# A change to a kernel

A Trainium2 kernel in Tile for eight cores. Each change is traced through the code before it is run; then its result is given, and at the end why.

## The inputs

From the reference program:

~~~python
kernel_name = 'mk_vit_tower_d1_tok_img2048_r4_07efa1'
~~~

The reference program's inputs, by name, type and shape, before any split over the cores:

~~~text
x: bfloat16 [16, 192, 64, 2]
L0_tok_log_dt: bfloat16 [192]
L0_tok_B_ri: bfloat16 [192, 64, 2]
L0_tok_inv_A_real: bfloat16 [192, 64]
L0_tok_A_imag: bfloat16 [192, 64]
L0_attn_W_in: bfloat16 [2048, 512]
L0_attn_conv_w: bfloat16 [1024, 1024]
L0_attn_W_x: bfloat16 [160, 1024]
L0_attn_W_dt: bfloat16 [1024, 128]
L0_attn_b_dt: bfloat16 [1024]
L0_attn_D: bfloat16 [1024]
L0_attn_W_out: bfloat16 [512, 1024]
L0_ffn_W_gate: bfloat16 [16, 512]
L0_ffn_W_qkv: bfloat16 [1536, 512]
~~~

## The kernel

This version passes the check below. Parts that the changes do not touch are left out, as marked.

~~~python
import math
import ml_dtypes
import numpy as np
import concourse.bass as bass
import concourse.tile as tile
from concourse import mybir
F32 = mybir.dt.float32
BF = mybir.dt.bfloat16
U32 = mybir.dt.uint32
AF = mybir.ActivationFunctionType
OP = mybir.AluOpType
AX = mybir.AxisListType
NB = 16
NT = 3
HD = 32
MAGIC = 12582912.0
TWO_PI = 6.2831845
BIG = -1.0e30
SCALE = 1.0 / math.sqrt(32.0)
GROUP = [list(range(8))]
K_ID, K_NID, K_COL, K_DEL, K_IOTA, K_OFF, K_SH, K_CO, K_J1, K_END = 0, 128, 256, 260, 292, 308, 436, 632, 824, 848
def input_shard_spec():
    return {
        "L0_attn_conv_w": (("core_a", "core_b", "hbm"), None),
        "L0_attn_D": (("core_a", "core_b", "hbm"),),
        "L0_attn_W_out": (None, ("core_a", "core_b", "hbm")),
    }
def _ramp():
    c = np.zeros((98, 1024), np.float32)
    for g in range(3):
        for j in range(8):
            c[32 * g + j, j * 128:(j + 1) * 128] = np.arange(128)
    c[96, :] = 1.0
    return c.astype(ml_dtypes.bfloat16)
def _constants():
    c = np.zeros((128, K_END), np.float32)
    c[:, K_ID:K_ID + 128] = np.eye(128)
    c[:, K_NID:K_NID + 128] = -np.eye(128)
    c[:64, K_COL] = -1.0
    c[64:, K_COL] = 1.0
    for hj in range(4):
        for hg in range(4):
            for q in range(8):
                c[hj * 32 + hg * 8 + q, K_DEL + hg * 8 + q] = 1.0
    c[:, K_IOTA:K_IOTA + 16] = np.arange(16)
    c[96, K_OFF:K_OFF + 64] = 0.25
    c[97, K_OFF + 64:K_OFF + 128] = 0.25
    for t in range(1, 3):
        o = K_SH + 98 * (t - 1)
        for g in range(3):
            for j in range(8):
                c[32 * g + 8 * t + j, o + 32 * g + j] = 1.0
        c[96, o + 96] = c[97, o + 97] = 1.0
    for g in range(3):
        for j in range(24):
            for s in range(2):
                for m in range(4):
                    c[32 * g + j, K_CO + s * 96 + j * 4 + m] = 128 * m
            c[32 * g + j, K_J1 + j] = 1.0
    c[96, K_CO:K_CO + 96] = 1.0
    c[97, K_CO + 96:K_CO + 192] = 1.0
    return c.astype(ml_dtypes.bfloat16)
def _masks():
    m = np.zeros((128, 388), np.float32)
    for hj in range(4):
        for h in range(2):
            for r in range(32):
                x = 32 * h + r
                m[32 * hj + r, 64 * h:64 * h + x] = BIG
                m[32 * hj + r, 128 + 64 * h + x + 1:192 + 64 * h] = BIG
                m[32 * hj + r, 256 + 64 * h + x] = 1.0
        for g in range(4):
            m[32 * hj + g, 384 + g] = 1.0
    return m.astype(ml_dtypes.bfloat16)
class Op:
    __slots__ = ("eng", "fn", "deps", "banks", "prio", "tab", "left", "end", "start", "who", "lag", "stage", "name", "rank")
class Plan:
    ENGINES = ("pe", "act", "dve", "pool", "sp", "net")
    def __init__(self, nbanks):
        self.ops, self.writer, self.readers, self.nbanks = [], {}, {}, nbanks
        self.level = 0
        self.stage = ""
        self.avail = {}
        self.users = {}
        self.last_of = {}
    def op(self, eng, fn, r="", w="", tab=None, lag=0.0, after=()):
        o = Op()
        o.eng = eng if isinstance(eng, dict) else dict([eng])
        o.fn, o.tab, o.lag, o.stage = fn, tab, lag, self.stage
        o.prio = self.level
        o.left, o.end, o.start, o.who, o.rank = 0, None, 0.0, None, 0.0
        o.name = w
        deps, rs, ws = set(after), r.split(), w.split()
        for k in rs + ws:
            if k in self.writer:
                deps.add(self.writer[k])
        for k in ws:
            deps.update(self.readers.get(k, ()))
        for k in ws:
            self.writer[k] = o
            self.readers[k] = []
        for k in rs:
            if k not in ws:
                self.readers.setdefault(k, []).append(o)
        o.left = max([self.avail.get(k, 0.0) for k in rs + ws] + [0.0])
        o.deps = deps
        o.banks = [k for k in dict.fromkeys(rs + ws) if k[0] == "@"]
        for b in o.banks:
            self.users.setdefault(b, []).append(o)
        self.ops.append(o)
        return o
    @staticmethod
    def hop(a, b):
        if a == b:
            return {"pe": 0.0, "dve": 0.11, "act": 0.06, "pool": 0.03}.get(a, 0.0)
        return 0.2 if a == "pe" or b == "pe" else 0.15
    def ranks(self):
        for o in reversed(self.ops):
            o.rank += min(o.eng.values()) + o.lag
            for d in o.deps:
                d.rank = max(d.rank, o.rank + 0.15)
    def order(self, quota, windows, rounds):
        self.ranks()
        for o in self.ops:
            o.rank -= o.prio
        best, chains = None, {o: o.rank for o in self.ops}
        for window in windows:
            for o in self.ops:
                o.rank = chains[o]
            for n in range(rounds):
                plan = self.forward(quota, window)
                if plan is None:
                    break
                total = max(o.end + o.lag for o in self.ops)
                print("TOTAL", window, n, total)
                if best is None or total < best[0]:
                    best = (total, plan[0], plan[1], [(o, o.who, o.start, o.end) for o in plan[0]])
                self.backward()
        for o, who, start, end in best[3]:
            o.who, o.start, o.end = who, start, end
        return best[1], best[2]
    def backward(self):
        left = {o: 0 for o in self.ops}
        for o in self.ops:
            for d in o.deps:
                left[d] += 1
        at, free = dict.fromkeys(self.ops, 0.0), dict.fromkeys(self.ENGINES, 0.0)
        ready = [o for o in self.ops if not left[o]]
        while ready:
            first = min(max(at[o], free[o.who]) for o in ready)
            o = max((o for o in ready if max(at[o], free[o.who]) <= first + 0.1), key=lambda o: o.end)
            done = max(at[o], free[o.who]) + o.end - o.start
            free[o.who], o.rank = done, done
            ready.remove(o)
            for d in o.deps:
                at[d] = max(at[d], done + d.lag + self.hop(d.who, o.who))
                left[d] -= 1
                if not left[d]:
                    ready.append(d)
    def forward(self, quota, window):
        for o in self.ops:
            o.end = None
        free = dict.fromkeys(self.ENGINES, 0.0)
        table = "exp"
        bank_free = [0.0] * self.nbanks
        owner, pending = {}, {b: len(u) for b, u in self.users.items()}
        live = {}
        rest, out = list(self.ops), []
        while rest:
            ready = []
            for o in rest:
                if any(d.end is None for d in o.deps):
                    continue
                new = [b for b in o.banks if b not in owner]
                if new:
                    idle = sorted(t for t in bank_free if t is not None)
                    if len(idle) < len(new) or live.get(o.stage, 0) + len(new) > quota.get(o.stage, self.nbanks):
                        continue
                best = None
                for who, cost in o.eng.items():
                    start = max(free[who], o.left)
                    for d in o.deps:
                        start = max(start, d.end + d.lag + self.hop(d.who, who))
                    if new:
                        start = max(start, idle[len(new) - 1] + 0.05)
                    extra = 1.3 if who == "act" and o.tab and o.tab != table else 0.0
                    key = start + (0.0 if "SET" in o.name else extra) + 1.3 * (cost - min(o.eng.values()))
                    if best is None or key < best[0]:
                        best = (key, o, who, start + extra, cost, new)
                ready.append(best)
            if not ready:
                return None
            first = min(ready, key=lambda c: c[0])
            _, o, who, start, cost, new = max((c for c in ready if c[2] == first[2] and c[0] <= first[0] + window), key=lambda c: c[1].rank)
            for b in new:
                i = min((t, n) for n, t in enumerate(bank_free) if t is not None)[1]
                owner[b], bank_free[i] = i, None
                live[o.stage] = live.get(o.stage, 0) + 1
            o.start, o.end, o.who = start, start + cost, who
            free[who] = o.end
            if who == "act" and o.tab:
                table = o.tab
            for b in o.banks:
                pending[b] -= 1
                if not pending[b]:
                    bank_free[owner[b]] = max(u.end for u in self.users[b]) + 0.2
                    live[self.users[b][0].stage] -= 1
            rest.remove(o)
            out.append(o)
        return out, owner
def c_act(n):
    return 0.055 + n * 0.000833
def c_dve(n, x=1):
    return 0.065 + n * 0.00105 / x
def c_pe(count, n):
    return count * max(n / 1950.0 + 0.001, 0.03)
def kernel(tc, ins, outs):
    nc = tc.nc
    out = outs[0]
    pe, act, dve, pool, sp = nc.tensor, nc.scalar, nc.vector, nc.gpsimd, nc.sync
    ET = mybir.EngineType
    SYNC = mybir.DependencyInfo(mybir.DependencyClass.Sync, mybir.DependencyReason.DATA)
    wz_done = []
    cst_d = nc.inline_tensor(_constants(), name="cst_tab")
    rmp_d = nc.inline_tensor(_ramp(), name="rmp_tab")
    msk_d = nc.inline_tensor(_masks(), name="msk_tab")
    pid = sp.partition_id()
    gid = pool.partition_id()
    P1, G1 = bass.ds(pid, 1), bass.ds(gid, 1)
    with (
        tc.sbuf_pool(name="w", bufs=1) as wp,
        tc.psum_pool(name="ps", bufs=1) as psp,
    ):
        def sb(shape, dt, name, tag=None):
            return wp.tile(shape, dt, name=name, tag=tag) if tag else wp.tile(shape, dt, name=name)
        wzT = sb([128, 8, 4, 128], BF, "wzT")
        wcT = sb([128, 8, 4, 128], BF, "wcT")
        woT = sb([128, 8, 512], BF, "woT")
        wkv = sb([128, 8, 4, 2, 64], BF, "wkv")
        wq = sb([128, 8, 4, 64], BF, "wq")
        xr = [sb([128, 512], BF, f"xr{t}") for t in range(NT)]
        hr = [sb([128, 512], BF, f"hr{t}") for t in range(NT)]
        ev = [sb([128, 8, 512], BF, f"ev{t}") for t in range(NT - 1)]
        evh = [sb([128, 8, 256], BF, f"evh{h}") for h in range(2)]
        shared = [wzT[:], wcT[:], woT[:], wkv[:], wq[:]] + [x[:] for x in xr + hr + ev + evh]
        pl = sb([24, 1], BF, "pl")
        pm = sb([24, 64], BF, "pm")
        pa = sb([24, 64], BF, "pa")
        pbi = sb([24, 64, 2], BF, "pbi")
        cst = sb([128, K_END], BF, "cst")
        lph = sb([98, 128], BF, "lph")
        lmg = sb([56, 128], BF, "lmg")
        convN = sb([128, 1024], BF, "convN", tag="slot3")
        win = sb([128, 8, 512], BF, "win", tag="slot1")
        dbc = sb([128, 128], BF, "dbc")
        wzN = sb([128, 512], BF, "wzN")
        woN = sb([128, 4, 128], BF, "woN")
        wqN = sb([128, 512], BF, "wqN")
        wvN = sb([64, 512], BF, "wvN")
        wgN = sb([16, 512], BF, "wgN")
        mk = sb([128, 388], BF, "mk")
        rmp = sb([98, 1024], BF, "rmp", tag="slot2")
        lphs = [lph, sb([98, 128], BF, "lph_1"), sb([98, 128], BF, "lph_2")]
        lmgs = [lmg, sb([56, 128], BF, "lmg_1"), sb([56, 128], BF, "lmg_2")]
        xc = [sb([128, 128], BF, f"xc{t}") for t in range(NT)]
        act.dma_start(out=cst[:], in_=cst_d[:, :])
        act.dma_start(out=rmp[:], in_=rmp_d[:, :])
        xv = ins["x"].rearrange("c (t j p) n r -> p t c j (n r)", t=3, j=8)
        def load_x(eng, one, t):
            eng.dma_start(out=xc[t][:], in_=xv[one, t].rearrange("o c j f -> (o c) j f"))
        sp.dma_start(out=pl[:], in_=ins["L0_tok_log_dt"].rearrange("(j p o) -> p j o", p=8, o=1)[P1].rearrange("a j o -> (a j) o"))
        sp.dma_start(out=pm[:], in_=ins["L0_tok_A_imag"].rearrange("(j p) n -> p j n", p=8)[P1].rearrange("a j n -> (a j) n"))
        sp.dma_start(out=pa[:], in_=ins["L0_tok_inv_A_real"].rearrange("(j p) n -> p j n", p=8)[P1].rearrange("a j n -> (a j) n"))
        pool.dma_start(out=pbi[:], in_=ins["L0_tok_B_ri"].rearrange("(j p) n r -> p j n r", p=8)[G1].rearrange("a j n r -> (a j) n r"))
        load_x(sp, P1, 0)
        wrows = ins["L0_attn_W_in"].rearrange("(r p) f -> r p f", p=128)
        sp.dma_start(out=wzN[:], in_=wrows[bass.ds(pid + 8, 1)].rearrange("o p f -> (o p) f"))
        sp.dma_start(out=convN[:], in_=ins["L0_attn_conv_w"][:, :])
        ones = sb([128, 512], BF, "ones")
        dve.memset(ones[:], 1.0)
        nhalf = sb([128, 1], F32, "nhalf")
        dve.memset(nhalf[:], -0.5)
        dve.memset(lph[:], 0.0)
        dve.memset(lmg[:], 0.0)
        winv = ins["L0_attn_W_in"][0:1024, :].rearrange("(a p) f -> p a f", p=128)
        qv = ins["L0_ffn_W_qkv"].rearrange("(s r p) f -> r s p f", s=3, r=8)
        ident = cst[:, K_ID:K_ID + 128]
        delta = cst[:, K_DEL:K_DEL + 32]
        iota = sb([128, 16], F32, "iota")
        plan = Plan(7)
        op = plan.op
        plan.avail.update({
            "cst": 3.0, "pl": 3.4, "pm": 3.8, "pa": 4.0, "pbi": 4.5, "xc0": 4.6, "lph": 1.0, "lmg": 1.0,
            "rmp": 3.6, "wzN": 5.4, "convN": 6.4})
        banks = {}
        def T(k):
            return banks[k]
        def named(name, shape, dt=F32):
            t = sb(shape, dt, name)
            return t
        cc_box = []
        def gather(dst, src, sem, pattern="R p f -> S p R f"):
            return cc_box[0].remote_dma_broadcast_einops(dst, src, remote_sem=cc_box[0].sems[sem], repeat=pattern)
        def send(items, sem, r, w, us, swap=False):
            def fn(e):
                tot = 0
                for dst, src, pat in items:
                    if swap:
                        tot += cc_box[0].remote_dma_broadcast_einops(dst, src, remote_sem=cc_box[0].sems[sem], rearrange=pat, sizes={"b": 2, "j": 8})
                    else:
                        tot += gather(dst, src, sem, pat)
                cc_box[0].wait_inc(cc_box[0].sems[sem], tot, acquire=[a for a, _, _ in items_full])
            items_full = [(d, s, p) for d, s, p in items]
            op(("pool", 0.12 * len(items)), fn, r, w + "_sent order")
            op(("net", us), None, w + "_sent", w, lag=1.0)
        ALL = "R p f -> S p R f"
        def any_(n, x=1):
            return {"act": c_act(n), "dve": c_dve(n, x)}
        def copy(e, dst, src):
            if e is act:
                return act.activation(dst, src, AF.Copy)
            return e.tensor_copy(dst, src)
        plan.stage, plan.level = "tok", 0
        dtv, ea = named("dtv", [24, 1]), named("ea", [24, 64])
        op(("act", 0.1), lambda e: act.activation(dtv[:], pl[:], AF.Exp), "pl", "dtv", tab="exp")
        def load(dst, src, name, kb, after="", eng="act"):
            def fn(e):
                d = e.dma_start(out=dst, in_=src)
                if e is sp:
                    tc.add_manual_dep(d.ins, wz_done[0].ins.name, SYNC, reason="the first exchange goes first")
            op((eng, 0.06 if eng == "act" else 0.4), fn, after, name + "_go")
            op(("net", kb / 340.0), None, name + "_go", name, lag=1.4)
        op(("act", 0.15), lambda e: act.activation(ea[:], pa[:], AF.Exp), "pa", "ea", tab="exp")
        load(win[:, 0:4], winv[:, 0:4], "win0", 512, "ea")
        load(win[:, 4:8], winv[:, 4:8], "win1", 512, "win0_go")
        ti0, ki, ti, lam = named("ti0", [24, 64]), named("ki", [24, 64]), named("ti", [24, 64]), named("lam", [24, 64])
        op(("dve", 0.16), lambda e: dve.tensor_scalar(ti0[:], pm[:], dtv[:], 1.0 / (2.0 * math.pi), OP.mult, OP.mult), "pm dtv", "ti0")
        op(("dve", 0.13), lambda e: dve.tensor_scalar(ki[:], ti0[:], MAGIC, -MAGIC, OP.add, OP.add), "ti0", "ki")
        op(("dve", 0.13), lambda e: dve.tensor_tensor(ti[:], ti0[:], ki[:], OP.subtract), "ti0 ki", "ti")
        op(("pool", 0.1), lambda e: pool.tensor_copy(lph[96:98, :], cst[96:98, K_OFF:K_OFF + 128]), "cst", "lph")
        def pieces(eng, src, dst, n, nm, dn, cp, sub):
            cur, ck = src[:], nm
            e_ = {"dve": dve, "pool": pool}[eng]
            for g in range(n):
                G = slice(32 * g, 32 * g + 24)
                op((eng, cp), lambda e, G=G, cur=cur: e_.tensor_copy(dst[G].rearrange("p (d n) -> p d n", d=2), cur.unsqueeze(1).to_broadcast([24, 2, 64])), ck, f"{dn}{g}")
                if g < n - 1:
                    N = slice(32 * g + 32, 32 * g + 56)
                    r = named(f"{nm}r{g}", [128, 64])
                    op((eng, sub), lambda e, r=r, cur=cur, G=G, N=N: e_.tensor_tensor(r[N], cur, dst[G, 0:64], OP.subtract), f"{ck} {dn}{g}", f"{nm}r{g}")
                    cur, ck = r[N], f"{nm}r{g}"
        pieces("dve", ti, lph, 3, "ti", "lph", 0.17, 0.135)
        op(("pool", 0.2), lambda e: pool.tensor_tensor(lam[:], ea[:], dtv[:].to_broadcast([24, 64]), OP.mult), "ea dtv", "lam")
        pieces("pool", lam, lmg, 2, "lam", "lmg", 0.25, 0.2)
        LPHS = {0: "lph lph0 lph1 lph2", 1: "lph_1", 2: "lph_2"}
        LMGS = {0: "lmg lmg0 lmg1", 1: "lmg_1", 2: "lmg_2"}
        def shift(t):
            def fn(e):
                sh = cst[0:98, K_SH + 98 * (t - 1):K_SH + 98 * t]
                pe.matmul(T(f"@sh{t}")[0:98, 0:128], lhsT=sh, rhs=lph[:], start=True, stop=True)
                pe.matmul(T(f"@sh{t}")[0:56, 128:256], lhsT=sh[0:56, 0:56], rhs=lmg[:], start=True, stop=True)
            op(("pe", 0.15), fn, f"{LPHS[0]} {LMGS[0]} cst me eaT mg00 mg01", f"@sh{t}")
            op({"dve": 0.2, "act": 0.16}, lambda e: copy(e, lphs[t][:], T(f"@sh{t}")[0:98, 0:128]), f"@sh{t}", f"lph_{t}")
            op({"dve": 0.2, "act": 0.16}, lambda e: copy(e, lmgs[t][:], T(f"@sh{t}")[0:56, 128:256]), f"@sh{t}", f"lmg_{t}")
        mg, sn, e2 = {}, {}, {}
        for t in range(NT):
            for hf in range(2):
                mg[t, hf] = sb([128, 512], BF, f"mg{t}{hf}")
                sn[t, hf] = sb([128, 512], BF, f"sn{t}{hf}")
                e2[t, hf] = sb([128, 4, 128], BF, f"e2{t}{hf}")
        nident = cst[:, K_NID:K_NID + 128]
        def phase(t):
            for hf in range(2):
                k = f"{t}{hf}"
                rm = rmp[:, hf * 512:hf * 512 + 512]
                op(("pe", 0.23), lambda e, rm=rm, k=k: pe.matmul(T("@u" + k)[:], lhsT=lphs[t][:], rhs=rm, start=True, stop=True), f"{LPHS[t]} rmp", "@u" + k)
                kk = sb([128, 512], BF, f"kk{k}", tag="kk" + k[1])
                op(("dve", 0.605), lambda e, kk=kk, k=k: dve.tensor_scalar(kk[:], T("@u" + k)[:], MAGIC, -MAGIC, OP.add, OP.add), "@u" + k, "kk" + k[1])
                def fv(e, kk=kk, rm=rm, k=k):
                    pe.matmul(T("@f" + k + "_")[:], lhsT=lphs[t][:], rhs=rm, start=True, stop=False)
                    pe.matmul(T("@f" + k + "_")[:], lhsT=nident, rhs=kk[:], start=False, stop=True)
                op(("pe", 0.45), fv, f"{LPHS[t]} rmp kk{k[1]} cst", "@f" + k + "_")
        def magn(t, after=""):
            for hf in range(2):
                k = f"{t}{hf}"
                op(("pe", 0.23), lambda e, hf=hf, k=k: pe.matmul(T("@m" + k)[:], lhsT=lmgs[t][:], rhs=rmp[0:56, hf * 512:hf * 512 + 512], start=True, stop=True), f"{LMGS[t]} rmp {after}", "@m" + k)
                op(("act", 0.48), lambda e, hf=hf, k=k: act.activation(mg[t, hf][:], T("@m" + k)[:], AF.Exp, scale=-1.0), "@m" + k, "mg" + k, tab="exp")
        def sines(t):
            for hf in range(2):
                k = f"{t}{hf}"
                op(("act", 0.48), lambda e, hf=hf, k=k: act.activation(sn[t, hf][:], T("@f" + k + "_")[:], AF.Sin, scale=TWO_PI), f"@f{k}_ me eaT mg00 mg01", "sn" + k, tab="sin")
        def fine(t, engs):
            for hf in range(2):
                k = f"{t}{hf}"
                op(engs, lambda e, hf=hf: e.tensor_tensor(e2[t, hf][:].rearrange("p j l -> p (j l)"), sn[t, hf][:], mg[t, hf][:], OP.mult), f"sn{k} mg{k}", "e2" + k)
        me, ke, se = named("me", [128, 192]), sb([128, 384], BF, "ke"), named("se", [128, 384])
        CO = cst[0:98, K_CO:K_CO + 192].rearrange("p (s jm) -> p s jm", s=2).unsqueeze(3).to_broadcast([98, 2, 96, 2])
        CM = cst[0:56, K_CO:K_CO + 96].unsqueeze(2).to_broadcast([56, 96, 2])
        def coarse(v, lhs, n, extra):
            k = lhs.shape[0]
            v = v[:, 0:192 * n].rearrange("p (s a e) -> p s a e", s=n, e=2)
            pe.matmul(v, lhsT=lhs, rhs=(CO if n == 2 else CM.unsqueeze(1)), start=True, stop=False)
            j1 = cst[0:k, K_J1:K_J1 + 24].unsqueeze(1).unsqueeze(3).to_broadcast([k, n, 24, 4])
            pe.matmul(v[:, :, :, 1].rearrange("p s (j m) -> p s j m", m=4), lhsT=lhs, rhs=j1, start=False, stop=extra is None)
            if extra is not None:
                pe.matmul(v.rearrange("p s a e -> p (s a e)"), lhsT=nident, rhs=extra, start=False, stop=True)
        op(("pe", 0.1), lambda e: coarse(T("@cm"), lmg[:], 1, None), LMGS[0] + " cst", "@cm")
# ... lines 408 to 413 left out
        def tps(e):
            v = T("@tp")[:, 0:96].rearrange("p (q j) -> p q j", q=4)
            for q, s in enumerate([pa[:], pm[:], pbi[:, :, 0], pbi[:, :, 1]]):
                for h in range(2):
                    pe.matmul(v[64 * h:64 * h + 64, q, :], lhsT=s, rhs=cst[0:24, K_ID:K_ID + 24], start=True, stop=True, tile_position=(0, 64 * h))
# ... lines 419 to 422 left out
        pmT, brT, biT = raw[:, 1, :], raw[:, 2, :], raw[:, 3, :]
        def tt(eng, dst, a, b, o, r, w):
            cost = {"pool": 0.19, "dve": 0.1}[eng]
            op((eng, cost), lambda e: e.tensor_tensor(dst, a, b, o), r, w)
        S = {}
        for n_ in "d1 d2 dd rd t1 t2 t3 t4 rn im rr ris".split():
            S[n_] = named("s_" + n_, [128, 24])
        tt("pool", S["d2"][:], pmT, pmT, OP.mult, "raw", "d2")
        tt("pool", S["t1"][:], biT, pmT, OP.mult, "raw", "t1")
        tt("pool", S["t4"][:], brT, pmT, OP.mult, "raw", "t4")
        tt("pool", S["d1"][:], eaT[:], eaT[:], OP.mult, "eaT", "d1")
        tt("pool", S["dd"][:], S["d1"][:], S["d2"][:], OP.add, "d1 d2", "dd")
        tt("pool", S["t2"][:], brT, eaT[:], OP.mult, "raw eaT", "t2")
        tt("pool", S["t3"][:], biT, eaT[:], OP.mult, "raw eaT", "t3")
        tt("pool", S["rn"][:], S["t1"][:], S["t2"][:], OP.subtract, "t1 t2", "rn")
        tt("pool", S["im"][:], S["t3"][:], S["t4"][:], OP.add, "t3 t4", "im")
        op(("dve", 0.22), lambda e: dve.reciprocal(S["rd"][:], S["dd"][:]), "dd", "rd")
        for k_, src, f_, H in (("rr", "rn", 2.0, 0), ("rr", "im", -2.0, 64), ("ris", "im", 2.0, 0), ("ris", "rn", -2.0, 64)):
            op(("dve", 0.1), lambda e, k_=k_, src=src, f_=f_, H=H: dve.scalar_tensor_tensor(S[k_][H:H + 64], S[src][H:H + 64], f_, S["rd"][H:H + 64], OP.mult, OP.mult), f"{src} rd", f"{k_}{H}")
        plan.stage, plan.level = "w", 0
        def transposed(name, blocks, dst, r, w):
            n = blocks[0].shape[0]
            def fn(e):
                ps = T("@" + name)
                for i, b in enumerate(blocks):
                    pe.transpose(ps[:, i * n:(i + 1) * n], b, cst[0:n, K_ID:K_ID + n])
            op(("pe", 0.4), fn, r + " cst", "@" + name)
            def fc(e):
                r_ = copy(e, dst, T("@" + name)[:, 0:n * len(blocks)])
                if name == "wzt":
                    wz_done.append(r_)
            op(any_(n * len(blocks), 2), fc, "@" + name, w)
        bf_banks = {"@wzt", "@cvt0", "@cvt1", "@wot", "@wkt", "@wqt", "@wgt"}
        wz_my = sb([128, 4, 128], BF, "wz_my")
        transposed("wzt", [wzN[:, k * 128:(k + 1) * 128] for k in range(4)], wz_my[:].rearrange("p k i -> p (k i)"), "wzN", "wz_my")
        send([(wzT[:].rearrange("p r k i -> p r (k i)"), wz_my[:].rearrange("p k i -> p (k i)"), ALL)], 0, "wz_my", "wzT", 2.9)
        convT = sb([128, 8, 128], BF, "convT", tag="pth2")
        for h in range(2):
            transposed(f"cvt{h}", [convN[:, (4 * h + k) * 128:(4 * h + k + 1) * 128] for k in range(4)], convT[:, 4 * h:4 * h + 4].rearrange("p k i -> p (k i)"), "convN", f"convT{h}")
        load(dbc[:], ins["L0_attn_D"][:].partition_broadcast(128), "dbc", 60, "wzT_sent", "sp")
        load(woN[:], ins["L0_attn_W_out"].rearrange("(a p) f -> p a f", p=128), "woN", 250, "wzT_sent", "sp")
        for s in range(2):
            load(wqN[64 * s:64 * s + 64, :], qv[P1, s + 1].rearrange("o p f -> (o p) f"), f"wqN{s}", 64, "woN_go", "sp")
        load(wvN[:], qv[P1, 0].rearrange("o p f -> (o p) f"), "wvN", 64, "woN_go", "sp")
        for t in (1, 2):
            load(xc[t][:], xv[P1, t].rearrange("o c j f -> (o c) j f"), f"xc{t}", 60, "woN_go", "sp")
        load(wgN[:], ins["L0_ffn_W_gate"][:, :], "wgN", 16, "woN_go", "sp")
        load(mk[:], msk_d[:, :], "mk", 83, "woN_go", "sp")
        wo_my = sb([128, 512], BF, "wo_my")
        transposed("wot", [woN[:, a, :] for a in range(4)], wo_my[:], "woN", "wo_my")
        for kh in range(2):
            def fold(e, kh=kh):
                for h in range(4):
                    for k in range(4 * kh, 4 * kh + 4):
                        pe.matmul(T("@wc")[:, h * 128:(h + 1) * 128], lhsT=win[:, k, h * 128:(h + 1) * 128], rhs=convT[:, k, :], start=k == 0 and h == 0, stop=k == 7 and h == 3)
            op(("pe", 1.2), fold, f"win{kh} convT{kh}", "@wc")
        wc_my = sb([128, 4, 128], BF, "wc_my")
        op(("dve", 0.605), lambda e: dve.scalar_tensor_tensor(wc_my[:], T("@wc")[:].rearrange("p (h i) -> p h i", h=4), 0.5, dbc[:].unsqueeze(1).to_broadcast([128, 4, 128]), OP.mult, OP.mult), "@wc dbc", "wc_my")
        send([(wcT[:].rearrange("p r k i -> p r (k i)"), wc_my[:].rearrange("p k i -> p (k i)"), ALL)], 2, "wc_my", "wcT", 2.9)
        send([(woT[:], wo_my[:], ALL)], 1, "wo_my", "woT", 2.9)
        wkv_my = sb([128, 4, 2, 64], BF, "wkv_my")
        transposed("wkt", [wqN[:, k * 128:(k + 1) * 128] for k in range(4)], wkv_my[:].rearrange("p k s i -> p (k s i)"), "wqN0 wqN1", "wkv_my")
        send([(wkv[:].rearrange("p r k s i -> p r (k s i)"), wkv_my[:].rearrange("p k s i -> p (k s i)"), ALL)], 3, "wkv_my", "wkv", 2.9)
        wq_my = sb([128, 4, 64], BF, "wq_my")
        transposed("wqt", [wvN[:, k * 128:(k + 1) * 128] for k in range(4)], wq_my[:].rearrange("p k i -> p (k i)"), "wvN", "wq_my")
        send([(wq[:].rearrange("p r k i -> p r (k i)"), wq_my[:].rearrange("p k i -> p (k i)"), ALL)], 4, "wq_my", "wq", 1.5)
        wgT = sb([128, 4, 16], BF, "wgT")
        transposed("wgt", [wgN[:, k * 128:(k + 1) * 128] for k in range(4)], wgT[:].rearrange("p k i -> p (k i)"), "wgN", "wgT")
        op(("pool", 0.14), lambda e: pool.tensor_copy(iota[:], cst[:, K_IOTA:K_IOTA + 16]), "cst", "iota")
        plan.stage, plan.level = "tok", 0
        tch = named("tch", [128, 1])
# ... lines 494 to 496 left out
        EA, EB = named("EA", [128, 192]), named("EB", [128, 192])
# ... lines 498 to 505 left out
        RR = S["rr"][:].unsqueeze(2).to_broadcast([128, 24, 4])
        RI = S["ris"][:].unsqueeze(2).to_broadcast([128, 24, 4])
        D_A, D_B = DA[:].rearrange("p (j m) -> p j m", m=4), DB[:].rearrange("p (j m) -> p j m", m=4)
# ... lines 509 to 512 left out
        EPQ = {"dve": 0.17, "pool": 0.28}
# ... lines 514 to 517 left out
        def layernorm(bank, nm):
            st, mv, ve, rs = named(nm + "st", [128, 6]), named(nm + "mv", [128, 2]), named(nm + "ve", [128, 1]), named(nm + "rs", [128, 1])
            xn = sb([128, 512], BF, nm + "xn", tag="xnA" if nm[0] == "A" else "xn" + nm)
            xk = "xnA" if nm[0] == "A" else "xn" + nm
            op(("dve", 0.6), lambda e: dve.bn_stats(st[:], T(bank)[:]), bank, nm + "st")
            op(("dve", 0.075), lambda e: dve.bn_aggr(mv[:], st[:]), nm + "st", nm + "mv")
            op(("dve", 0.07), lambda e: dve.tensor_scalar(ve[:], mv[:, 1:2], 1e-5, None, OP.add), nm + "mv", nm + "ve")
            op(("pool", 0.505), lambda e: pool.tensor_tensor(rs[:], ve[:], nhalf[:], OP.pow), nm + "ve", nm + "rs")
            nr = named(nm + "nr", [128, 1])
            if nm != "A0":
                op(("pool", 0.12), lambda e: pool.tensor_scalar(nr[:], mv[:, 0:1], rs[:], -1.0, OP.mult, OP.mult), f"{nm}mv {nm}rs", nm + "nr")
            def norm(e):
                if e is act:
                    act.activation(xn[:], T(bank)[:], AF.Identity, scale=rs[:], bias=nr[:])
                else:
                    dve.tensor_scalar(xn[:], T(bank)[:], mv[:, 0:1], rs[:], OP.subtract, OP.mult)
            if nm == "A0":
                op(("dve", 0.72), norm, f"{bank} {nm}mv {nm}rs", xk)
            else:
                op({"dve": 0.72, "act": 0.665}, norm, f"{bank} {nm}mv {nm}rs {nm}nr", xk)
            return xn, xk
        def flipped(xn, xk, nm):
            xT = named(nm + "T", [128, 4, 128], BF)
            pk = "@" + nm + "p"
            bf_banks.add(pk)
            def tr(e):
                for k in range(4):
                    pe.transpose(T(pk)[:, k * 128:(k + 1) * 128], xn[:, k * 128:(k + 1) * 128], ident)
            op(("pe", c_pe(4, 128)), tr, xk, pk)
            op(any_(512, 2), lambda e: copy(e, xT[:].rearrange("p k t -> p (k t)"), T(pk)[:]), pk, nm + "T")
            return xT
        hT, lnT = {}, {}
        def tok(t):
            xr = xc[t][:].rearrange("p (n r) -> p r n", r=2)
            ak, hk, nk_ = f"@a{t}", f"@hT{t}", f"@h{t}"
            def fa(e):
                for s in range(2):
                    for half in range(2):
                        pe.matmul(T(ak)[64 * half:64 * half + 64, s * 128:(s + 1) * 128], lhsT=xr[:, half ^ s, :], rhs=ident, start=True, stop=True, tile_position=(0, 64 * half))
            op(("pe", 0.3), fa, f"xc{t} cst", ak)
            if t == 0:
                asrc, akey = (lambda: T(ak)), ak
            else:
                a_sb = sb([128, 256], BF, f"a_sb{t}")
                op(("act", 0.27), lambda e: act.activation(a_sb[:], T(ak)[:, 0:256], AF.Copy), ak, f"a_sb{t}")
                asrc, akey = (lambda: a_sb), f"a_sb{t}"
            ms = []
            for s, F_ in ((0, Ptv), (1, Qtv)):
                m = sb([128, 8, 4, NB], BF, f"mm{t}{s}")
                op(("dve", 0.605) if t == 0 else {"dve": 0.605, "pool": 1.2}, lambda e, s=s, F_=F_, m=m: e.tensor_tensor(
                    m[:],
                    asrc()[:, s * 128:(s + 1) * 128].rearrange("p (c j) -> p j c", j=8).unsqueeze(2).to_broadcast([128, 8, 4, NB]),
                    F_[:, 8 * t:8 * t + 8, :].unsqueeze(3).to_broadcast([128, 8, 4, NB]),
                    OP.mult), f"{akey} {'PQ'[s]}t", f"mm{t}{s}")
                ms.append(m)
            def fh(e):
                for j in range(8):
                    for s in range(2):
                        pe.matmul(T(hk)[:, j * 64:(j + 1) * 64], lhsT=e2[t, j // 4][:, j % 4, :], rhs=ms[s][:, j].rearrange("p l c -> p (l c)"), start=s == 0, stop=s == 1)
# ... lines 577 to 580 left out
            def fn(e):
                for l in range(4):
                    pe.matmul(T(nk_)[:, l * 128:(l + 1) * 128], lhsT=h[:, l, :], rhs=ident, start=True, stop=True)
# ... lines 584 to 590 left out
        MOVE = "R (S b j) f -> S (b j R) f"
        def mixer(t):
# ... lines 593 to 597 left out
                def fz(e, hf=hf, zk=zk):
                    for i in range(4):
                        for kk in range(4):
                            pe.matmul(T(zk)[:, i * 128:(i + 1) * 128], lhsT=wzT[:, 4 * hf + i, kk, :], rhs=lnT[t][:, kk, :], start=kk == 0, stop=kk == 3)
                def fx(e, hf=hf, xk=xk):
                    for i in range(4):
                        for kk in range(4):
                            pe.matmul(T(xk)[:, i * 128:(i + 1) * 128], lhsT=wcT[:, 4 * hf + i, kk, :], rhs=lnT[t][:, kk, :], start=kk == 0, stop=kk == 3)
# ... lines 606 to 612 left out
            def fo0(e):
                for l in range(4):
                    pe.matmul(T(ok)[:, l * 128:(l + 1) * 128], lhsT=hT[t][:, l, :], rhs=ident, start=l == 0, stop=False)
                for i in range(4):
                    pe.matmul(T(ok)[:], lhsT=yz[:, i, :], rhs=woT[:, i, :], start=False, stop=False)
            def fo1(e):
                for i in range(4, 8):
                    pe.matmul(T(ok)[:], lhsT=yz[:, i, :], rhs=woT[:, i, :], start=False, stop=i == 7)
# ... lines 621 to 624 left out
            xn, xk = layernorm(ok, f"B{t}")
            send([(xr[t][:], xn[:], MOVE)], 5 + t, xk, f"xr{t}", 0.37, True)
            op(("act", 0.48), lambda e: act.activation(h1[:], T(ok)[:], AF.Copy), ok, f"h1{t}")
            send([(hr[t][:], h1[:], MOVE)], 8 + t, f"h1{t}", f"hr{t}", 0.37, True)
            l2Ts[t] = flipped(xr[t], f"xr{t}", f"B{t}")
        def keys(t):
            l2T = l2Ts[t]
            LK = f"B{t}T"
            def fg(e):
                for k in range(4):
                    pe.matmul(T(f"@g{t}")[:, 0:16], lhsT=l2T[:, k, :], rhs=wgT[:, k, :], start=k == 0, stop=k == 3)
# ... lines 636 to 650 left out
                def fkv(e, s=s, bk=bk):
                    for k in range(4):
                        pe.matmul(T(bk)[:].rearrange("p (r i) -> p r i", r=8), lhsT=l2T[:, k, :], rhs=wkv[:, :, k, s, :], start=k == 0, stop=k == 3)
                op(("pe", c_pe(4, 512)), fkv, f"{LK} wkv", bk)
                op(("dve", 0.605), lambda e, s=s, bk=bk: dve.tensor_tensor(kvm[:, :, s, :], T(bk)[:].rearrange("p (h d) -> p h d", d=HD), ind[:, s, :].unsqueeze(2).to_broadcast([128, 16, HD]), OP.mult), f"{bk} ind{s}{t}", f"kvm{t}{s}")
            def fks(e):
                for h in range(16):
                    pe.matmul(T(f"@ks{t}")[:, 0:64], lhsT=ident, rhs=kvm[:, h].rearrange("p s d -> p (s d)"), start=h == 0, stop=h == 15)
# ... lines 659 to 664 left out
            def fq(e):
                for g in range(4):
                    for k in range(4):
                        for e_ in range(2):
                            pe.matmul(T(f"@q{t}")[64 * e_:64 * e_ + 64, g * 128:(g + 1) * 128], lhsT=wq[:, 2 * g + e_, k, :], rhs=l2T[:, k, :], start=k == 0, stop=k == 3, tile_position=(0, 64 * e_))
            op(("pe", 1.17), fq, f"{LK} wq", f"@q{t}")
            qT = sb([128, 4, 128], BF, f"qT{t}")
            op(any_(512), lambda e: copy(e, qT[:].rearrange("p g x -> p (g x)"), T(f"@q{t}")[:]), f"@q{t}", f"qT{t}")
            qTs[t] = qT
        BANKED = [(hj, slice(32 * hj, 32 * hj + 32), b, slice(64 * b, 64 * b + 64)) for hj in range(4) for b in range(2)]
        def attention(t):
# ... lines 676 to 680 left out
            for gi, us in enumerate(groups):
                nu, new = len(us), us[-1] == t
                part = named(f"nmp{t}{gi}", [128, 4, 4]) if len(groups) > 1 else nmx
                parts.append(part)
                kr = " ".join(f"kT{u}" for u in us)
                for pair in range(2):
                    bks = {hj: f"@s1{t}_{gi}{hj}" for hj in (2 * pair, 2 * pair + 1)}
                    def fs(e, us=us, nu=nu, new=new, bks=bks):
                        v = {hj: T(b)[:, 0:256 * nu].rearrange("p (g u k) -> p g u k", g=4, u=nu) for hj, b in bks.items()}
                        for g in range(4):
                            for hj, R, b, H in BANKED:
                                if hj in bks:
                                    pe.matmul(v[hj][H, g].rearrange("p u k -> p (u k)"), lhsT=qT[R, g, H], rhs=kTs[R, b, us[0]:us[0] + nu, :].rearrange("p u k -> p (u k)"), start=g == 0, stop=not new and g == 3, tile_position=(32 * hj, 64 * b))
                        if new:
                            for h in range(2):
                                for hj, R, b, H in BANKED:
                                    if hj in bks:
                                        pe.matmul(v[hj][H, :, nu - 1, :], lhsT=mk[R, 64 * h:64 * h + 64], rhs=mk[R, 256 + 64 * h:320 + 64 * h].unsqueeze(1).to_broadcast([32, 4, 64]), start=False, stop=h == 1, tile_position=(32 * hj, 64 * b))
                    op(("pe", 0.15 + 0.1 * nu + (0.27 if new else 0.0)), fs, f"qT{t} {kr} mk", " ".join(bks.values()))
                    for hj, bk in bks.items():
                        op(("dve", c_dve(256 * nu)), lambda e, hj=hj, bk=bk, part=part, nu=nu: dve.tensor_reduce(part[:, hj, 0:4], T(bk)[:, 0:256 * nu].rearrange("p (g k) -> p g k", g=4), AX.X, OP.max, negate=True), bk, f"nmx{t}_{gi}{hj}")
                        nms.append(f"nmx{t}_{gi}{hj}")
            if len(groups) > 1:
                op(("dve", 0.08), lambda e: dve.tensor_tensor(nmx[:, :, 0:4], parts[0][:], parts[1][:], OP.min), " ".join(nms), f"nmx{t}")
                nms = [f"nmx{t}"]
            bf_banks.add(f"@nt{t}")
            op(("pe", 0.07), lambda e: pe.transpose(T(f"@nt{t}")[:, 0:128], nmx[:].rearrange("p a b -> p (a b)"), ident), " ".join(nms) + " cst", f"@nt{t}")
            dm = sb([128, 4, 128], BF, f"dm{t}", tag=f"dm{t}")
            op(("dve", 0.605), lambda e: dve.tensor_tensor(dm[:], T(f"@nt{t}")[:, 0:128].unsqueeze(1).to_broadcast([128, 4, 128]), mk[:, 384:388].unsqueeze(2).to_broadcast([128, 4, 128]), OP.mult), f"@nt{t} mk", f"dm{t}")
            pts = {}
            for gi, us in enumerate(groups):
                nu, new = len(us), us[-1] == t
                pt = sb([128, 4, nu, 4, 64], BF, f"pt{t}{gi}", tag={"00": "slot3", "10": "slot1", "20": "slot2", "21": "pth2"}[f"{t}{gi}"])
                kr = " ".join(f"kT{u}" for u in us)
                for pair in range(2):
                    bks = {hj: f"@s2{t}_{gi}{hj}" for hj in (2 * pair, 2 * pair + 1)}
                    def fs2(e, us=us, nu=nu, new=new, bks=bks):
                        v = {hj: T(b)[:, 0:256 * nu].rearrange("p (u g q) -> p u g q", g=4, u=nu) for hj, b in bks.items()}
                        for ui in range(nu):
                            for hj, R, b, H in BANKED:
                                if hj in bks:
                                    pe.matmul(v[hj][H, ui], lhsT=ones[R, 0:64], rhs=dm[R, :, H], start=ui == 0, stop=False, tile_position=(32 * hj, 64 * b))
                        for ui, u in enumerate(us):
                            for hj, R, b, H in BANKED:
                                if hj in bks:
                                    pe.matmul(v[hj][H, ui], lhsT=kTs[R, b, u, :], rhs=qT[R, :, H], start=False, stop=not new and ui == nu - 1, tile_position=(32 * hj, 64 * b))
                        if new:
                            for h in range(2):
                                for hj, R, b, H in BANKED:
                                    if hj in bks:
                                        pe.matmul(v[hj][H, nu - 1], lhsT=mk[R, 128 + 64 * h:192 + 64 * h], rhs=mk[R, 256 + 64 * h:320 + 64 * h].unsqueeze(1).to_broadcast([32, 4, 64]), start=False, stop=h == 1, tile_position=(32 * hj, 64 * b))
                    op(("pe", (0.32 if new else 0.05) + 0.28 * nu), fs2, f"qT{t} {kr} dm{t} mk", " ".join(bks.values()))
                    for hj, bk in bks.items():
                        op(("act", c_act(256 * nu)), lambda e, hj=hj, pt=pt, bk=bk, nu=nu: act.activation(pt[:, hj].rearrange("p u g q -> p (u g q)"), T(bk)[:, 0:256 * nu], AF.Exp, scale=SCALE), bk, f"pt{t}_{gi}{hj}", tab="exp")
                        for ui, u in enumerate(us):
                            pts[u, hj] = (pt[:, hj, ui], f"pt{t}_{gi}{hj}")
            yk = [f"@y{t}0", f"@y{t}1"]
            for n, hj in enumerate(range(4)):
                def fy(e, n=n, hj=hj):
                    yv = [T(y)[:, 0:264].rearrange("p (g j d) -> p g j d", g=2, j=4) for y in yk]
                    for u in range(t + 1):
                        for g in range(4):
                            for b in range(2):
                                H = slice(64 * b, 64 * b + 64)
                                pe.matmul(yv[g // 2][H, g % 2, hj, :], lhsT=pts[u, hj][0][H, g, :], rhs=vs[u][H, :], start=n == 0 and u == 0 and g % 2 == 0, stop=n == 3 and u == t and g % 2 == 1, tile_position=(64 * b, 64 * b))
                op(("pe", 0.16 * (t + 1)), fy, " ".join(pts[u, x][1] for u in range(t + 1) for x in range(hj, max(hj, 2) + 1)) + " " + " ".join(f"vs{u}" for u in range(t + 1)), " ".join(yk))
            rden, y1, ot = named(f"rden{t}", [128, 16]), sb([128, 512], BF, f"y1{t}", tag="y1"), sb([128, 512], BF, f"ot{t}")
            ov = out[:, :, :].rearrange("(r b) (t p) f -> t b p r f", b=2, t=NT)
            for h in range(2):
                yv = lambda h=h: T(yk[h])[:, 0:264].rearrange("p (n d) -> p n d", d=33)
                C = slice(256 * h, 256 * h + 256)
                op(("dve", 0.12), lambda e, h=h, yv=yv: dve.reciprocal(rden[:, 8 * h:8 * h + 8], yv()[:, :, 32]), yk[h], f"rden{t}{h}")
                op(("dve", 0.335), lambda e, h=h, yv=yv, C=C: dve.tensor_tensor(y1[:, C].rearrange("p (n d) -> p n d", d=HD), yv()[:, :, 0:32], rden[:, 8 * h:8 * h + 8].unsqueeze(2).to_broadcast([128, 8, HD]), OP.mult), f"{yk[h]} rden{t}{h}", f"y1{h}")
                op(("dve", 0.2), lambda e, C=C: dve.tensor_tensor(ot[:, C], y1[:, C], hr[t][:, C], OP.add), f"y1{h} hr{t}", f"ot{t}{h}")
            halves = [0, 1] if t == 2 else [None]
            for h in halves:
                C = slice(0, 512) if h is None else slice(256 * h, 256 * h + 256)
                e_ = ev[t][:] if h is None else evh[h][:]
                send([(e_, ot[:, C], ALL)], 11 + t + (h or 0), f"ot{t}0 ot{t}1" if h is None else f"ot{t}{h}", f"ev{t}{h}", 2.9 if h is None else 1.5)
                for b in range(2):
                    op(("sp", 0.1), lambda e, C=C, e_=e_, b=b: sp.dma_start(out=ov[t, b][:, :, C], in_=e_[64 * b:64 * b + 64]), f"ev{t}{h}", f"out{t}{h}{b}_go")
                    op(("net", 1.57 if h is None else 0.79), None, f"out{t}{h}{b}_go", f"out{t}{h}{b}", lag=1.5)
        def set_stage(s, lv):
            plan.stage, plan.level = s, lv
        set_stage("tok", 0); tok(0)
        set_stage("m", 0); mixer(0)
        set_stage("k", 0); keys(0)
        set_stage("tok", 4)
        for t in (1, 2):
            shift(t)
        for t in (1, 2):
            phase(t)
        for t in (1, 2):
            sines(t)
        op(("act", 0.06), lambda e: act.activation(tch[:], nhalf[:], AF.Exp), "sn10 sn11 sn20 sn21", "EXPSET", tab="exp")
        for t in (1, 2):
            set_stage("tok", 4 + 2 * t)
            magn(t, "sn10 sn11 sn20 sn21")
            fine(t, {"pool": 1.15, "dve": 0.335})
        for t in (1, 2):
            set_stage("tok", 4 * t); tok(t)
            set_stage("m", 4 * t); mixer(t)
            set_stage("k", 0); keys(t)
        for t in range(NT):
            set_stage("a", t); attention(t)
        order, owner = plan.order({"tok": 4, "w": 2, "m": 3, "k": 2, "a": 6}, (0.1, 0.2, 0.3, 0.5, 0.7, 1.0), 8)
        handles = {"pe": pe, "act": act, "dve": dve, "pool": pool, "sp": sp, "net": None}
        idle = psp.tile([128, 128], F32, name="idle", tag="idle")
        last = [0.8]
        def keep_warm(o):
            gap, each = o.start - last[0], 0.107 if o.start < 5.2 else 0.06
            for _ in range(max(0, int((gap - 0.12) * (0.95 if o.start < 16 else 0.6) / each))):
                pe.matmul(idle[:], lhsT=ones[:, 0:128], rhs=ones[:, 0:128], start=True, stop=True)
            last[0] = o.end
        def issue(o):
            if o.who == "pe":
                keep_warm(o)
            for b in o.banks:
                if b not in banks:
                    dt = BF if b in bf_banks else F32
                    banks[b] = psp.tile([128, 512], dt, name="b_" + b[1:], tag=f"bank{owner[b]}")
            if o.fn is not None:
                o.fn(handles[o.who])
        with tc.manual_schedule(engines={ET.PE, ET.Activation, ET.DVE, ET.Pool}):
            with tc.collective(replica_groups=GROUP, shared_outs=shared, sems=15) as cc:
                cc_box.append(cc)
                for o in order:
                    issue(o)
~~~

## The check

Each version is built for the chip and then run in the instruction-level simulator with its race detector on. The run must end, and the outputs must be finite and agree with the reference within bounds. A version can fail by a data race, a semaphore race, a deadlock, NaN or inf, wrong values, a read of memory that it has not written, or a refusal by the build. The simulator fills memory that was never written with NaN and refuses most reads of bytes that still belong to an earlier tile. Tile gives a tile its slot at its first write; tiles of one tag take their slots in the order in which the code first writes them, while other ready work may be reordered; a deadlock over slots is found when the kernel is built.

## Change 1, to the kernel above

~~~diff
--- before.py
+++ after.py
@@ -4,6 +4,7 @@
 import concourse.bass as bass
 import concourse.tile as tile
 from concourse import mybir
+from concourse.libnrt import PhysicalAddress, get_dma_mask_from_physical, logical_to_physical_core_id
 F32 = mybir.dt.float32
 BF = mybir.dt.bfloat16
 U32 = mybir.dt.uint32
@@ -208,6 +209,16 @@
             rest.remove(o)
             out.append(o)
         return out, owner
+def gather_to_first(tc, cc, items):
+    for arm in tc.SwitchCoreId([mybir.EngineType.Pool], n=512):
+        rank = arm.logical % 8
+        cores = [logical_to_physical_core_id(arm.logical - rank + r, arm.node_id_4, trn_type="TRN2") for r in range(8)]
+        masks = [get_dma_mask_from_physical(c, cores[0]) for c in cores]
+        to = PhysicalAddress.from_phys(cores[0], node_id=arm.node_id_4)
+        for sem, dst, src in items:
+            cc.remote_dma(dst[:, rank], src, remote_sem=cc.sems[sem], pid=to.pnc, routing_id=to.rid, dma_engine_mask=masks[rank])
+            if rank == 0:
+                cc.wait_inc(cc.sems[sem], sum(bin(m).count("1") for m in masks), acquire=[dst])
 def c_act(n):
     return 0.055 + n * 0.000833
 def c_dve(n, x=1):
@@ -298,7 +309,7 @@
         def named(name, shape, dt=F32):
             t = sb(shape, dt, name)
             return t
-        cc_box = []
+        cc_box, finals, stores = [], [], []
         def gather(dst, src, sem, pattern="R p f -> S p R f"):
             return cc_box[0].remote_dma_broadcast_einops(dst, src, remote_sem=cc_box[0].sems[sem], repeat=pattern)
         def send(items, sem, r, w, us, swap=False):
@@ -756,9 +767,12 @@
             for h in halves:
                 C = slice(0, 512) if h is None else slice(256 * h, 256 * h + 256)
                 e_ = ev[t][:] if h is None else evh[h][:]
-                send([(e_, ot[:, C], ALL)], 11 + t + (h or 0), f"ot{t}0 ot{t}1" if h is None else f"ot{t}{h}", f"ev{t}{h}", 2.9 if h is None else 1.5)
+                def fsend(e, sem=11 + t + (h or 0), e_=e_, ot=ot, C=C):
+                    finals.append((sem, e_, ot[:, C]))
+                op(("pool", 0.12), fsend, f"ot{t}0 ot{t}1" if h is None else f"ot{t}{h}", f"ev{t}{h}_sent order")
+                op(("net", 0.5 if h is None else 0.3), None, f"ev{t}{h}_sent", f"ev{t}{h}", lag=1.0)
                 for b in range(2):
-                    op(("sp", 0.1), lambda e, C=C, e_=e_, b=b: sp.dma_start(out=ov[t, b][:, :, C], in_=e_[64 * b:64 * b + 64]), f"ev{t}{h}", f"out{t}{h}{b}_go")
+                    op(("sp", 0.1), lambda e, C=C, e_=e_, b=b: stores.append((ov[t, b][:, :, C], e_[64 * b:64 * b + 64])), f"ev{t}{h}", f"out{t}{h}{b}_go")
                     op(("net", 1.57 if h is None else 0.79), None, f"out{t}{h}{b}_go", f"out{t}{h}{b}", lag=1.5)
         def set_stage(s, lv):
             plan.stage, plan.level = s, lv
@@ -806,3 +820,6 @@
                 cc_box.append(cc)
                 for o in order:
                     issue(o)
+                gather_to_first(tc, cc, finals)
+                for dst, src in stores:
+                    sp.dma_start(out=dst, in_=src)
~~~

### Trace

1. The diff, hunk by hunk.
 - Import: `PhysicalAddress`, `get_dma_mask_from_physical`, `logical_to_physical_core_id`; no memory.
 - `gather_to_first`: a switch over core ids on Pool, `n=512`, with one `cc.remote_dma` per item and arm, and a `wait_inc` only under `if rank == 0`. It touches `ev0`, `ev1`, `evh0`, `evh1` and semaphores 11 to 14.
 - `cc_box, finals, stores`: two new Python lists.
 - `attention`: `send` is replaced by `fsend`, which appends to `finals`; the two SP stores become appends to `stores`. The net cost changes from 2.9 to 0.5 and from 1.5 to 0.3.
 - Tail: after the issue loop, `gather_to_first(tc, cc, finals)`, then every store through `sp.dma_start`.
 No tile, pool tag or PSUM bank is added.

2. Late binding: does each appended tuple hold the right tile?
 `fsend` binds `sem`, `e_`, `ot` and `C` as defaults. For t=0: (11, `ev[0][:]`, `ot[:, 0:512]`). For t=1: (12, `ev[1][:]`, ...). For t=2, h=0: (13, `evh[0][:]`, columns 0:256); h=1: (14, `evh[1][:]`, columns 256:512).
 The store lambda binds `C`, `e_` and `b`. It leaves `ov` and `t` free, but those belong to one call of `attention`, so each lambda keeps its own. Four entries go into `finals` and eight into `stores`. The default arguments and the per-call scope close this question.

3. Are the planner's keys still consistent?
 `fsend` is a Pool op that reads the `ot` keys and writes `ev{t}{h}_sent order`; the net op writes `ev{t}{h}`; the SP op reads it. Because the append happens in an issued op, all twelve appends precede the tail. The list `o.banks` is empty for these ops, so bank ownership is unaffected except through a changed order, which the planner recomputes from the same dependency keys. The smaller costs change the planner's ranks and its planned times.

4. Shapes of the remote writes.
 `dst[:, rank]` on [128, 8, 512] gives [128, 512], and the source is `ot[:, 0:512]`, also [128, 512]. For the halves it is [128, 256] on both sides. With rank 0, 3 and 7 the slots 0, 3 and 7 of the second dimension are written. This agrees with `"R p f -> S p R f"`, which puts the sender's rank R after p. The store reads `e_[64 * b:64 * b + 64]` as [64, 8, 512] against `ov[t, b]` with p, r, f. Both sides are BF-typed tiles, so no cast enters here.

5. Semaphores: can different increments meet one wait?
 Items use 11, 12, 13 and 14, and `sems=15` makes 14 the last legal index. Earlier sends use 0 to 4, 5+t (5 to 7) and 8+t (8 to 10). No index is shared.
 The wait on rank 0 asks for the sum over eight senders of the bits in `masks[r]`, where sender r uses exactly `masks[rank]` as its engine mask. That assumes one increment per participating engine. The Trainium skill (DMA: Bandwidth & Descriptors) says that each participating engine's last descriptor posts a strongly ordered +1. How the remote form completes the remainder is not shown, so the count is consistent with the page but not proved by it.

6. Can rank 0 wait for ever?
 Each rank takes its own arm and issues four remote writes before it needs anything from the others at this point. Rank 0 issues item 0, waits on semaphore 11, then issues item 1, and so on. Ranks 1 to 7 have no `wait_inc` in the arm, so their sends wait for no count on semaphores 11 to 14. Their earlier exchanges on semaphores 0 to 10 were emitted before and come from all ranks. No circular wait appears.

7. Are `ot` reads ordered behind the VectorE writes?
 `ot[:, C]` is written by `dve.tensor_tensor(ot[:, C], y1[:, C], hr[t][:, C], OP.add)`, traced earlier in the program. The Pool reads in the arms come later in program order, so the dependency tracking has a read after a write to order. The tail call stays inside `tc.collective`, where `cc` is alive.

8. Is core 0's `ev` read by SP after the data land?
 On rank 0, `wait_inc(..., acquire=[dst])` names the whole of `ev[t][:]` or `evh[h][:]`, and the SP stores come after it in the trace. The acquire marks `dst` as written, so a later SP read takes a dependency on that Pool instruction. For rank 0 every one of the eight slots is written by a sender before the acquire passes. Core 0's output is therefore sound as far as the printed lines show.

9. Who writes `ev` on cores 1 to 7?
 Before the change, `gather(dst, src, sem, pat)` broadcast to every S, so each core received eight slots, and each core waited. Now every `cc.remote_dma` has `pid=to.pnc, routing_id=to.rid` with `to` built from `cores[0]`. For rank 3, the write goes to core 0's slot 3; nothing goes to core 3's own `ev`. Even a core's own slot is not filled locally.
 The other writers of `ev` and `evh` would have to be elsewhere: the tiles appear in `shared` and in `attention`'s send, and no memset of them is printed. The left-out lines of attention, keys, mixer and tok are partly hidden, but `ev` serves only the final gather in the printed lines.

10. Do cores 1 to 7 read those bytes?
 The tail is `for dst, src in stores: sp.dma_start(out=dst, in_=src)`, outside the `for arm` loop and outside any `if rank == 0`. All eight cores run it. On core 3 the first store reads `ev[0][0:64]`, 64 x 8 x 512 elements, into rows of `out`. The tile `ev0` has no `tag` that another tile shares, in a pool with `bufs=1`, so its slot held no earlier tile; the bytes are the simulator's NaN fill.
 The question whether the `wait_inc` orders this read is empty on core 3, since its arm has no `wait_inc`. The eight stores cover t = 0, 1 and both halves of t = 2, b = 0 and 1, so the whole `out` of cores 1 to 7 becomes NaN.

11. Could that be harmless?
 It would be harmless only if the outputs of cores other than the first are not inspected. The name `gather_to_first` suggests that intention, but no printed line says the comparison is limited to core 0. The stated condition is that the outputs must be finite. The bytes were not left by another tile, so the refusal for stale tiles does not apply; the visible sign is NaN carried by a plain copy into an output.

12. Remaining hazards.
 The DMA issue from SP is legal for an SBUF source and a DRAM destination. SBUF growth is nil. Remote writes into core 0's `ev` meet no other reader before the acquire. The switch with `n=512` produces many arms, each with four remote DMAs.

13. Weighing.
 The one certain fact on every schedule is that cores 1 to 7 store an `ev` that nobody wrote there. It shows first as NaN in their outputs; a complaint about the unwritten read itself is the nearest alternative. A pass remains possible if only the first core's output is compared, in which case the riskiest access, core 0's store of `ev`, is closed by `acquire=[dst]`. The forecast is NaN in an output.

Verdict before the run: it produces NaN or inf (chance of passing: 36 in 100).

### Result

The version read memory that it had not written, or went out of bounds.

~~~text
concourse.bass_interp.WorkerFailure: Worker process crashed during simulation: 2 (exit code 1), 4 (exit code 1), 5 (exit code 1), 6 (exit code 1), 7 (exit code 1), 8 (exit code 1)
Worker 2 raised RuntimeError: Attempt to read data for sbuf tensor ev0_115 (id: 17) accessed memory that's uninitialized
(The other workers' errors are in this exception's `raised`, and on stderr.)
~~~

## Trying a fix

Steps 9 and 10 found this fault: `ev0_115` is the tile `ev0`, that is `ev[0]`, read by the unguarded stores in the tail. Worker 2 stops there at a read of uninitialized memory, the alternative of step 13, before NaN can reach `out`. Worker 1 is absent from the list.

~~~diff
--- before.py
+++ after.py
@@ -210,6 +210,6 @@
             out.append(o)
         return out, owner
-def gather_to_first(tc, cc, items):
-    for arm in tc.SwitchCoreId([mybir.EngineType.Pool], n=512):
+def gather_to_first(tc, cc, items, stores):
+    for arm in tc.SwitchCoreId([mybir.EngineType.Pool, mybir.EngineType.SP], n=512):
         rank = arm.logical % 8
         cores = [logical_to_physical_core_id(arm.logical - rank + r, arm.node_id_4, trn_type="TRN2") for r in range(8)]
@@ -220,4 +220,7 @@
             if rank == 0:
                 cc.wait_inc(cc.sems[sem], sum(bin(m).count("1") for m in masks), acquire=[dst])
+        if rank == 0:
+            for dst, src in stores:
+                tc.nc.sync.dma_start(out=dst, in_=src)
 def c_act(n):
     return 0.055 + n * 0.000833
@@ -821,5 +824,3 @@
                 for o in order:
                     issue(o)
-                gather_to_first(tc, cc, finals)
-                for dst, src in stores:
-                    sp.dma_start(out=dst, in_=src)
+                gather_to_first(tc, cc, finals, stores)
~~~

Only rank 0 now reads `ev` and `evh`, in the arm that declares their counts, so each store waits for its `acquire`. The other ranks read nothing unwritten. New risks are SP as a second engine of the switch, eight stores in every rank 0 arm, and a check that inspects the unwritten `out` of the other cores. The remote counts of semaphores 11 to 14 may also prove wrong. The name `gather_to_first` makes a pass somewhat likelier than a failure. Chance of passing: 66 in 100.

The patched version passed the check.

Worker 3 is absent from the list of crashed workers too, so absence from it does not single out the receiving core. The pass confirms that the receiving core's stores read written data and that the counts on semaphores 11 to 14 suffice; the patched version was not run on a chip. It cures the fault and keeps the send to one core. It gives up the copy of `out` on the other seven cores, whose rows the check evidently does not need. No run tested a hunk alone, so SP in the switch is not proven necessary apart from the guard.

## Why change 1 failed

The deciding rule, from the message, is that the simulator refuses a read of SBUF that was never written. Before the change, the broadcast filled `ev` and `evh` on every core, and each core's stores waited for its own `acquire`. After it, the padded count at the join gave cores 1 to 7 a wait with no data behind it.

On a chip (not run) cores 1 to 7 would copy stale SBUF into their own `out`. The original had all cores store the same rows and passed the race detector, so `out` is likely one per core. The repair leaves the others unwritten, so likely only the checker objects.

The trace in hindsight. The forecast named the wrong failure: NaN in an output, where the read itself was refused. Steps 9 and 10 decide the case and hold as to who writes and who reads `ev`.

Step 11, "the visible sign is NaN carried by a plain copy into an output", is false: the simulator stops the uninitialized read. Steps 10 ("becomes NaN") and 13 ("shows first as NaN") share this.

Step 6, "waits on semaphore 11, then issues item 1", is false: by default `wait_inc` executes nothing and holds no engine. Step 8, "a dependency on that Pool instruction", is false: the store waits for the count.

Step 10, "empty on core 3", is false: a store after the join waits for the padded largest total.

Step 4's "no cast" guesses the dtype of `out`. Step 13's "A pass remains possible if only the first core's output is compared" is false: the read is refused on every core that receives nothing, whichever outputs are compared. Step 11's condition, that the outputs of the other cores are not inspected, is therefore not enough for a pass.

To carry over. When a broadcast to all cores becomes a send to one core, check that every later read of the destination buffers, such as the output stores, runs only on the core that receives, or on a core where something else has written those bytes. A padded wait after a switch brings no data to the other cores.
